# A change to a kernel

A Trainium2 kernel in raw Bass. Each change is traced through the code before it is run; then its result is given, and at the end why.

## The inputs

From the reference program:

~~~python
kernel_name = 'mk_adj_ffn_d1_adj_r2_56a2d4'
~~~

The reference program's inputs, by name, type and shape:

~~~text
x: float32 [8, 1024, 128]
adj: float32 [8, 1024, 1024]
nodemask: float32 [8, 1024]
L0_gnn_weight: float32 [5, 128, 128]
L0_gnn_w_ih: float32 [384, 128]
L0_gnn_w_hh: float32 [384, 128]
L0_gnn_b_ih: float32 [384]
L0_gnn_b_hh: float32 [384]
L0_ffn_Wr: float32 [128, 8]
L0_ffn_br: float32 [8]
L0_ffn_W1: float32 [8, 128, 256]
L0_ffn_b1: float32 [8, 256]
L0_ffn_W2: float32 [8, 256, 128]
L0_ffn_b2: float32 [8, 128]
L0_ffn_gamma: float32 [128]
L0_ffn_beta: float32 [128]
~~~

## The kernel

This version passes the check below. Parts that the changes do not touch are left out, as marked.

~~~python
from contextlib import ExitStack
import concourse.bass as bass
from concourse import mybir
ALU = mybir.AluOpType
ACT = mybir.ActivationFunctionType
F32 = mybir.dt.float32
F32R = mybir.dt.float32r
U8 = mybir.dt.uint8
U32 = mybir.dt.uint32
AX_X = mybir.AxisListType.X
P = 128
LN_EPS = 1e-5
TOP_K = 2
CAPACITY_FACTOR = 1.25
def exact(ap):
    return ap.bitcast(F32)
def build_gnn_ffn(nc, x, adj, nodemask, gnn_w, w_ih, w_hh, b_ih, b_hh, Wr, br, W1, b1, W2, b2, gamma, beta, out):
    B, N, D = x.shape
    LAYERS = gnn_w.shape[0]
    E, _, F = W1.shape
    KB = N // P
    HW = N // 2
    HK = KB // 2
    G = 3 * D
    PAIRS = B // 2
    SLOTS = 4
    S_PAIR = SLOTS * LAYERS
    LAST = LAYERS - 1
    CHUNKS = 2 * KB
    FB = F // P
    UNITS = 2 * TOP_K * FB
    CAPACITY = float(-(-B * N * 5 // (4 * E)))
    assert D == P and HW == 512 and CHUNKS == SLOTS * (LAYERS - 1) and FB == 2 and UNITS == 8 and PAIRS >= 2
    wc_dram = nc.dram_tensor("wc_dram", [LAYERS, P, 2 * G], F32, kind="Internal").ap()
    x1_dram = nc.dram_tensor("x1_dram", [B, N, D], F32, kind="Internal").ap()
    z_dram = nc.dram_tensor("z_dram", [B, N, D], F32, kind="Internal").ap()
    def batch(t, b):
        return t.rearrange("b (k p) d -> b p k d", p=P)[b]
    adj_rows = adj.rearrange("b i j -> (b i) j")
    with ExitStack() as whole:
        def alloc_in(stack, space):
            return lambda name, shape, dt=F32: stack.enter_context(space(name, shape, dt))
        def sem_in(stack):
            return lambda name: stack.enter_context(nc.semaphore(name))
        sb = alloc_in(whole, nc.sbuf_tensor)
        sem = sem_in(whole)
# ... lines 47 to 52 left out
        xn = [sb(f"xn{n}", [P, KB, D]) for n in range(2)]
# ... lines 54 to 64 left out
        def detach(eng):
            eng.sem_inc(waits_passed, 1)
        def token_stats(dve, blocks, src, stat6, mv, step_sem, step, done_sem):
            if not (isinstance(step, int) and step == 1):
                dve.wait_ge(done_sem, step - 1)
            for k in range(blocks):
                ins = nc.vector.bn_stats(stat6[:, k, :], src[:, k, :])
            ins.then_inc(step_sem, 1)
            dve.wait_ge(step_sem, step)
            detach(dve)
            for k in range(blocks):
                ins = nc.vector.bn_aggr(mv[:, k, :], stat6[:, k, :])
            ins.then_inc(done_sem, 1)
        def inverse_deviation(pool, mv, rstd, stats_sem, stats_count, step_sem, step, done_sem):
            pool.wait_ge(stats_sem, stats_count)
            detach(pool)
            blocks = mv.shape[1]
            nc.gpsimd.tensor_scalar(rstd[:, 0:blocks], mv[:, :, 1], LN_EPS, None, ALU.add).then_inc(step_sem, 1)
            pool.wait_ge(step_sem, step)
            nc.gpsimd.tensor_tensor(rstd[:, 0:blocks], rstd[:, 0:blocks], neg_half[:, 0:blocks], ALU.pow).then_inc(done_sem, 1)
        def norm_apply(pool, blocks, src, dst, mv, rstd, stats_sem, stats_count, step_sem, step, done_sem):
            pool.wait_ge(stats_sem, stats_count)
            detach(pool)
            nc.gpsimd.tensor_scalar(rstd[:, 0:blocks], mv[:, :, 1], LN_EPS, None, ALU.add).then_inc(step_sem, 1)
            pool.wait_ge(step_sem, step)
            nc.gpsimd.tensor_tensor(rstd[:, 0:blocks], rstd[:, 0:blocks], neg_half[:, 0:blocks], ALU.pow).then_inc(step_sem, 1)
            pool.wait_ge(step_sem, step + 1)
            detach(pool)
            for k in range(blocks):
                ins = nc.gpsimd.tensor_scalar(dst[:, k, :], src[:, k, :], mv[:, k, 0:1], rstd[:, k:k + 1],
                                              ALU.subtract, ALU.mult)
            ins.then_inc(done_sem, 1)
        with ExitStack() as phase1:
            sb = alloc_in(phase1, nc.sbuf_tensor)
# ... lines 99 to 121 left out
            rstd_first = sb("rstd_first", [P, KB])
# ... lines 123 to 131 left out
            def compare_first(c):
                nc.vector.tensor_scalar(a_mat[c // KB][:, c % KB, :], a_first[c % 6], 0.0, None, ALU.not_equal).then_inc(a_compared, 1)
            with ExitStack() as stage0:
                sb0, ps0, sem = alloc_in(stage0, nc.sbuf_tensor), alloc_in(stage0, nc.psum_tensor), sem_in(stage0)
# ... lines 136 to 138 left out
                mask_nat = sb0("mask_nat", [B * KB, P])
                wc_split = [w_cur[0][:], hT_hi[1][:, 0:2 * G], hT_lo[1][:, 0:2 * G]] + [a_mat[1][:, KB - k, 0:2 * G] for k in (2, 1)]
                ps_ih, ps_hh, ps_wt = ps0("ps_ih", [P, G]), ps0("ps_hh", [P, G]), ps0("ps_wt", [P, 2, 512])
                ps_mask = ps0("ps_mask", [P, B * KB])
                ps_wc = [ps0(f"ps_wc{i}", [P, G]) for i in range(2)]
                w_loaded, mask_loaded, bias_loaded = (sem(n) for n in ("w_loaded", "mask_loaded", "bias_loaded"))
                x_loaded = [sem(f"x_loaded{n}") for n in range(2)]
                transposed, turned, hi_done, wc_done, wc_lo_done, bias_added = (
                    sem(n) for n in ("transposed", "turned", "hi_done", "wc_done", "wc_lo_done", "bias_added"))
                block = stage0.enter_context(nc.Block())
                @block.sync
                def _(sp):
                    sp.dma_start(w_ih_nat[:], w_ih.rearrange("(g p) d -> p g d", p=P)).then_inc(w_loaded, 16)
                    sp.dma_start(w_hh_nat[:], w_hh.rearrange("(g p) d -> p g d", p=P)).then_inc(w_loaded, 16)
                    sp.dma_start(w_nat[:], gnn_w.rearrange("l d e -> d l e")).then_inc(w_loaded, 16)
                    for lane in range(2):
                        sp.dma_start(xn[lane][:], batch(x, lane)).then_inc(x_loaded[lane], 16)
                    for c in range(CHUNKS - 2):
                        if c >= 6:
                            sp.wait_ge(a_compared, c - 5)
                        sp.dma_start(a_first[c % 6], adj_rows[c * P:(c + 1) * P, :]).then_inc(first_loaded[c % 6], 16)
                @block.scalar
                def _(act):
                    act.dma_start(mask_nat[:], nodemask.rearrange("b (k p) -> (b k) p", p=P)).then_inc(mask_loaded, 16)
                    with nc.allow_non_contiguous_dma(reason="384 bias values, one per partition"):
                        act.dma_start(bias_ih[:], b_ih.rearrange("(g p) -> p g", p=P)).then_inc(bias_loaded, 16)
                        act.dma_start(bias_hh[:], b_hh.rearrange("(g p) -> p g", p=P)).then_inc(bias_loaded, 16)
                    act.wait_ge(transposed, 2)
                    nc.scalar.activation(w_hhT[:, 0:G], ps_hh[:], ACT.Copy).then_inc(hi_done, 1)
                    for n in range(LAYERS):
                        act.wait_ge(wc_done, n + 1)
                        nc.scalar.activation(wc_split[n][:, 0:G], ps_wc[n % 2][:], ACT.Copy).then_inc(hi_done, 1)
                        act.wait_ge(wc_lo_done, n + 1)
                        if n == 0:
                            nc.scalar.activation(w_cur[1][:], w_cur[0][:], ACT.Copy).then_inc(w_cur_loaded[1], 16)
                            act.sem_inc(w_cur_loaded[0], 16)
                        act.dma_start(wc_dram[n], exact(wc_split[n])).then_inc(wc_stored, 16)
                @block.gpsimd
                def _(pool):
                    nc.gpsimd.memset(ident[:], 0.0).then_inc(ident_zero, 1)
                    nc.gpsimd.memset(neg_half[:], -0.5).then_inc(consts_ready, 1)
                    nc.gpsimd.memset(ones[:], 1.0).then_inc(consts_ready, 1)
                    nc.gpsimd.memset(minus_ones[:], -1.0).then_inc(consts_ready, 1)
                    nc.gpsimd.iota(iota_e[:], pattern=[[1, E]], base=0, channel_multiplier=0,
                                   allow_small_or_imprecise_dtypes=True).then_inc(consts_ready, 1)
                    pool.wait_ge(ident_zero, 1)
                    nc.gpsimd.affine_select(out=ident[:], in_=ident[:], compare_op=ALU.not_equal, fill=1.0, base=0,
                                            pattern=[[-1, P]], channel_multiplier=1).then_inc(ident_ready, 1)
                    pool.wait_ge(consts_ready, 4)
                    inverse_deviation(pool, mv1[0], rstd_first, stats_done, 1, norm_step, 1, norm_step)
                    norm_apply(pool, KB, xn[1], xn[1], mv1[1], rstd, stats_done, 2, norm_step, 3, ln1_done[1])
                    pool.wait_ge(ln1_done[1], 1)
                @block.tensor
                def _(pe):
                    pe.wait_ge(ident_ready, 1)
                    pe.wait_ge(w_loaded, 48)
                    for g in range(3):
                        tr = nc.tensor.transpose(ps_ih[:, g * D:(g + 1) * D], w_ih_nat[:, g, :], ident[:])
                    tr.then_inc(transposed, 1)
                    for g in range(3):
                        tr = nc.tensor.transpose(ps_hh[:, g * D:(g + 1) * D], w_hh_nat[:, g, :], ident[:])
                    tr.then_inc(transposed, 1)
                    for n in range(LAYERS):
                        tr = nc.tensor.transpose(ps_wt[:, n // 4, n % 4 * D:(n % 4 + 1) * D], w_nat[:, n, :], ident[:])
                    tr.then_inc(transposed, 1)
                    pe.wait_ge(mask_loaded, 16)
                    nc.tensor.transpose(ps_mask[:], mask_nat[:], ident[0:B * KB, 0:B * KB]).then_inc(transposed, 1)
                    pe.wait_ge(turned, 3)
                    for n in range(LAYERS):
                        if n >= 2:
                            pe.wait_ge(wc_lo_done, n - 1)
                        nc.tensor.matmul(ps_wc[n % 2][:], w_T[:, n, :], w_ihT[:], start=True, stop=True).then_inc(wc_done, 1)
                @block.vector
                def _(dve):
                    def compare(c):
                        dve.wait_ge(first_loaded[c % 6], 16 * (c // 6 + 1))
                        compare_first(c)
                    dve.wait_ge(transposed, 1)
                    nc.vector.tensor_copy(w_ihT[:], ps_ih[:]).then_inc(turned, 1)
                    dve.wait_ge(transposed, 3)
                    nc.vector.tensor_copy(w_T[:, 0:4, :], ps_wt[:, 0, :].rearrange("p (l d) -> p l d", d=D)).then_inc(turned, 1)
                    nc.vector.tensor_copy(w_T[:, 4, :], ps_wt[:, 1, 0:D]).then_inc(turned, 1)
                    for lane in range(2):
                        dve.wait_ge(x_loaded[lane], 16)
                        token_stats(dve, KB, xn[lane], stat6, mv1[lane], stats_step, lane + 1, stats_done)
                    compare(0)
                    for n in range(LAYERS):
                        dve.wait_ge(hi_done, 2 + n)
                        nc.vector.tensor_tensor(wc_split[n][:, G:2 * G], ps_wc[n % 2][:], exact(wc_split[n][:, 0:G]),
                                                ALU.subtract).then_inc(wc_lo_done, 1)
                        if n == 0:
                            dve.wait_ge(norm_step, 2)
                        for k in range(2 * n, min(2 * n + 2, KB)):
                            ins = nc.vector.tensor_scalar(xn[0][:, k, :], xn[0][:, k, :], mv1[0][:, k, 0:1], rstd_first[:, k:k + 1],
                                                          ALU.subtract, ALU.mult)
                        if n == 3:
                            ins.then_inc(ln1_done[0], 1)
                        compare(n + 1)
                    for c in range(LAYERS + 1, KB):
                        compare(c)
                    dve.wait_ge(hi_done, 1)
                    nc.vector.tensor_tensor(w_hhT[:, G:2 * G], ps_hh[:], exact(w_hhT[:, 0:G]), ALU.subtract).then_inc(turned, 1)
                    dve.wait_ge(transposed, 4)
                    nc.vector.tensor_copy(mask_tok[:], ps_mask[:]).then_inc(turned, 1)
                    dve.wait_ge(bias_loaded, 32)
                    nc.vector.tensor_tensor(bias_rz[:], bias_ih[:, 0:2], bias_hh[:, 0:2], ALU.add).then_inc(bias_added, 1)
            with ExitStack() as stage1:
                ps1, sem = alloc_in(stage1, nc.psum_tensor), sem_in(stage1)
                ps_agg = [ps1(f"ps_agg{h}", [P, HW]) for h in range(2)]
                ps_t = [ps1(f"ps_t{h}", [P, HW]) for h in range(2)]
                ps_r, ps_z, ps_hn, ps_in = (ps1(n, [P, HW]) for n in ("ps_r", "ps_z", "ps_hn", "ps_in"))
# ... lines 250 to 265 left out
                def half(h):
                    return slice(h * HW, (h + 1) * HW)
                def hblocks(h):
                    return slice(h * HK, (h + 1) * HK)
                def flat(ap):
                    return ap.rearrange("p k d -> p (k d)")
                def before(q):
                    return (q - 1) % SLOTS // 2, (q - 1) % 2
                @block.sync
                def _(sp):
                    def chunk(p, l, q):
                        c = CHUNKS * (p + 1) + SLOTS * (l - 1) + q
                        sp.wait_ge(a_compared, c - 1)
                        sp.dma_start(a_raw[:, q % 2], adj_rows[bass.ds(c * P, P), :]).then_inc(a_raw_loaded[q % 2], 16)
                    def weights(lane, layer, slots_done):
                        sp.wait_ge(z_mm, slots_done)
                        sp.dma_start(exact(w_cur[lane][:]), wc_dram[layer]).then_inc(w_cur_loaded[lane], 16)
                    def pair(p, last):
                        if not last:
                            for lane in range(2):
                                sp.wait_ge(hT_ready[lane], 2 * LAYERS * p + 2)
                                detach(sp)
                                sp.wait_ge(nat_ready, S_PAIR * p + 2 + 2 * lane)
                                sp.dma_start(xn[lane][:], batch(x, 2 * p + 2 + lane)).then_inc(xn_loaded[lane], 16)
                        weights(0, 1, S_PAIR * p + 2)
                        with sp.Fori(1, LAST) as l:
                            if not last:
                                chunk(p, l, 0)
                                chunk(p, l, 1)
                            weights(1, l, S_PAIR * p + SLOTS * l)
                            if not last:
                                chunk(p, l, 2)
                                chunk(p, l, 3)
                            weights(0, l + 1, S_PAIR * p + SLOTS * l + 2)
                        if not last:
                            chunk(p, LAST, 0)
                            chunk(p, LAST, 1)
                        weights(1, LAST, S_PAIR * p + SLOTS * LAST)
                        if not last:
                            chunk(p, LAST, 2)
                            chunk(p, LAST, 3)
                            weights(0, 0, S_PAIR * p + SLOTS * LAST + 2)
                            weights(1, 0, S_PAIR * (p + 1))
                    for c in range(CHUNKS - 2, CHUNKS):
                        sp.wait_ge(a_compared, c - 5)
                        sp.dma_start(a_first[c % 6], adj_rows[c * P:(c + 1) * P, :]).then_inc(first_loaded[c % 6], 16)
                    for dst, src in ((Wr_sb[:], Wr), (br_row[:], br.rearrange("(o e) -> o e", o=1)), (b1_sb[:], b1), (b2_sb[:], b2),
                                     (gb_row[:, 0, :], gamma.rearrange("(o d) -> o d", o=1)),
                                     (gb_row[:, 1, :], beta.rearrange("(o d) -> o d", o=1))):
                        sp.dma_start(dst, src).then_inc(params_loaded, 16)
                    sp.wait_ge(wc_stored, 16 * LAYERS)
                    with sp.Fori(0, PAIRS - 1) as p:
                        pair(p, False)
                    pair(PAIRS - 1, True)
                    for lane in range(2):
                        sp.wait_ge(x1_done, 4 * (PAIRS - 1) + 2 * lane + 2)
                        sp.dma_start(batch(x1_dram, B - 2 + lane), xbuf[lane][:]).then_inc(x_last_stored, 16)
                    sp.wait_ge(x_last_stored, 32)
                @block.gpsimd
                def _(pool):
                    def norm_out(p, lane, number):
                        b = 2 * p + lane
                        pool.wait_ge(x1_done, 2 * b + 2)
                        detach(pool)
                        pool.dma_start(batch(x1_dram, b), xbuf[lane][:]).then_inc(x1z_stored, 16)
                        norm_apply(pool, KB, xbuf[lane], z_nat, mv2[lane], rstd, stats_done, number + 1,
                                   norm_step, 2 * number + 1, ln2_done)
                        pool.wait_ge(ln2_done, b + 1)
                        detach(pool)
                        pool.dma_start(batch(z_dram, b), z_nat[:]).then_inc(x1z_stored, 16)
                        nc.gpsimd.tensor_tensor(z_fold[:], z_nat[:, 0:HK, :], z_nat[:, HK:KB, :], ALU.add).then_inc(fold_step, 1)
                        pool.wait_ge(fold_step, 3 * b + 1)
                        nc.gpsimd.tensor_tensor(z_fold[:, 0:2, :], z_fold[:, 0:2, :], z_fold[:, 2:4, :], ALU.add).then_inc(fold_step, 1)
                        pool.wait_ge(fold_step, 3 * b + 2)
                        nc.gpsimd.tensor_tensor(zsum[:, b, :], z_fold[:, 0, :], z_fold[:, 1, :], ALU.add).then_inc(fold_step, 1)
                        pool.wait_ge(x1z_stored, 32 * b + 32)
                        pool.wait_ge(fold_step, 3 * b + 3)
                        pool.dma_start(xbuf[lane][:], batch(x, b + 2)).then_inc(xbuf_loaded[lane], 16)
                    pool.wait_ge(first_loaded[(CHUNKS - 1) % 6], 16 * ((CHUNKS - 1) // 6 + 1))
                    for lane in range(2):
                        pool.dma_start(xbuf[lane][:], batch(x, lane)).then_inc(xbuf_loaded[lane], 16)
                    with pool.Fori(0, PAIRS - 1) as p:
                        for lane in range(2):
                            number = 4 * p + 2 + lane
                            norm_apply(pool, KB, xn[lane], xn[lane], mv1[lane], rstd, stats_done, number + 1,
                                       norm_step, 2 * number + 1, ln1_done[lane])
                            pool.wait_ge(ln1_done[lane], p + 2)
                        for lane in range(2):
                            norm_out(p, lane, 4 * p + 4 + lane)
                    pool.wait_ge(params_loaded, 96)
                    nc.gpsimd.tensor_scalar(Wr_sb[:], Wr_sb[:], 1.0 / N, None, ALU.mult).then_inc(wr_scaled, 1)
                    for n in range(4):
                        lane, h = n // 2, n % 2
                        inverse_deviation(pool, mv2[lane][:, hblocks(h), :], rstd_last[lane][:, hblocks(h)], last_stats, n + 1,
                                          last_step, 3 * n + 1, last_step)
                        pool.wait_ge(last_step, 3 * n + 2)
                        nc.gpsimd.tensor_tensor(mean_rstd[lane][:, hblocks(h)], mv2[lane][:, hblocks(h), 0],
                                                rstd_last[lane][:, hblocks(h)], ALU.mult).then_inc(last_step, 1)
                @block.tensor
                def _(pe):
                    def x_to_features(lane, h):
                        for k in range(HK):
                            tr = nc.tensor.transpose(ps_t[h][:, k * P:(k + 1) * P], xn[lane][:, h * HK + k, :], ident[:])
                        tr.then_inc(xt_done, 1)
# ... lines 370 to 498 left out
                    def new_x_tokens(lane, h):
                        nc.scalar.activation(nat_hi[lane][:, hblocks(h), :], xn[lane][:, hblocks(h), :],
                                             ACT.Copy).then_inc(nat_hi_done, 1)
                    def new_x_features(lane, h, number):
                        act.wait_ge(xt_done, number + 1)
                        nc.scalar.activation(hT[lane][:, half(h)], ps_t[h][:], ACT.Copy).then_inc(hT_hi_done[lane], 1)
                        nc.scalar.activation(hT_hi[lane][:, half(h)], ps_t[h][:], ACT.Copy).then_inc(hT_hi_done[lane], 1)
# ... lines 506 to 572 left out
                def _(dve):
                    def new_x_tokens(lane, h):
                        nc.vector.tensor_tensor(nat_lo[lane][:, hblocks(h), :], xn[lane][:, hblocks(h), :],
                                                exact(nat_hi[lane][:, hblocks(h), :]), ALU.subtract).then_inc(nat_ready, 1)
                    def new_x_features(lane, h, n):
                        dve.wait_ge(hT_hi_done[lane], 2 * n + 2)
                        nc.vector.tensor_tensor(hT_lo[lane][:, half(h)], ps_t[h][:], exact(hT_hi[lane][:, half(h)]),
                                                ALU.subtract).then_inc(hT_ready[lane], 1)
# ... lines 581 to 590 left out
                    def compare(p, l, n):
                        dve.wait_ge(a_raw_loaded[n % 2], 16 * (KB * p + 2 * (l - 1) + n // 2 + 1))
                        nc.vector.tensor_scalar(a_next[:, SLOTS * (l - 1) + n, :], a_raw[:, n % 2], 0.0, None,
                                                ALU.not_equal).then_inc(a_compared, 1)
# ... lines 595 to 599 left out
                    def slot(p, l, q, edge="", last=False):
# ... lines 601 to 648 left out
                        dve.wait_ge(n_act, s + 1)
                        nc.vector.tensor_tensor(diff[:], hT[lane][:, half(h)], cand[h][:], ALU.subtract).then_inc(diff_done, 1)
                        dve.wait_ge(z_act, s + 1)
                        dve.wait_ge(diff_done, s + 1)
                        nc.vector.tensor_tensor(gate_z[h][:], gate_z[h][:], diff[:], ALU.mult).then_inc(zd_done, 1)
                        dve.wait_ge(zd_done, s + 1)
                        nc.vector.tensor_tensor(hT[lane][:, half(h)], cand[h][:], gate_z[h][:], ALU.add).then_inc(h_done, 1)
                        if edge == "head" and q < 2:
                            new_x_features(1, h, 2 * t + h)
                        if edge == "tail" and q >= 2 and not last:
                            new_x_features(0, h, 2 * t + 2 + h)
                        if edge != "tail":
                            n = 2 * t + 2 + h
                            dve.wait_ge(hT_hi_done[lane], 2 * n + 2)
                            nc.vector.tensor_tensor(hT_lo[lane][:, half(h)], hT[lane][:, half(h)], exact(hT_hi[lane][:, half(h)]),
                                                    ALU.subtract).then_inc(hT_ready[lane], 1)
                    def pair(p, last):
                        slot(p, 0, 2, "", last)
# ... lines 667 to 677 left out
                    for c in range(KB, CHUNKS):
                        if c == CHUNKS - 2:
                            dve.wait_ge(wc_stored, 16 * LAYERS)
                        dve.wait_ge(first_loaded[c % 6], 16 * (c // 6 + 1))
                        compare_first(c)
                        if c == KB + 3:
                            dve.wait_ge(agg_hi_done, 1)
                            nc.vector.tensor_tensor(agg_lo[0][:], ps_agg[0][:], exact(agg_hi[0][:]), ALU.subtract).then_inc(agg_split, 1)
                    for h in range(2):
                        dve.wait_ge(nat_hi_done, h + 3)
# ... lines 688 to 703 left out
                    nc.vector.tensor_reduce(sumT[:, B - 2:B], ps_agg[0][:, 0:2 * (KB + 1)].rearrange("p (l c) -> p l c", c=KB + 1),
                                            AX_X, ALU.add).then_inc(sums_copied, 1)
        with ExitStack() as phase2:
            sb, ps, sem = alloc_in(phase2, nc.sbuf_tensor), alloc_in(phase2, nc.psum_tensor), sem_in(phase2)
            C = B * TOP_K
# ... lines 709 to 726 left out
            gamma_all, beta_all = sb("gamma_all", [P, D]), sb("beta_all", [P, D])
# ... lines 728 to 740 left out
            z_last_stored = sem("z_last_stored")
            ps_l1 = [ps(f"ps_l1_{i}", [P, HW]) for i in range(4)]
            ps_y = [ps(f"ps_y{h}", [P, HW]) for h in range(2)]
            ps_zt, ps_yt = ps("ps_zt", [P, HW]), ps("ps_yt", [P, HW])
            w_raw_loaded = [sem(f"w_raw_loaded{i}") for i in range(2)]
            w1_hi_done, w2_hi_done, w1_split, w2_split = (sem(n) for n in ("w1_hi_done", "w2_hi_done", "w1_split", "w2_split"))
            zt_done, zt_hi_done, zt_split = sem("zt_done"), sem("zt_hi_done"), sem("zt_split")
            l1_done, gelu_done, g_hi_done, g_split = (
                sem(n) for n in ("l1_done", "gelu_done", "g_hi_done", "g_split"))
            y_mm, y_copied, yt_done, res_added, res_step, res_stats = (
                sem(n) for n in ("y_mm", "y_copied", "yt_done", "res_added", "res_step", "res_stats"))
            out_step, rstd_done, out_normed, x_beta = (sem(n) for n in ("out_step", "rstd_done", "out_normed", "x_beta"))
            out_stored = [sem(f"out_stored{h}") for h in range(2)]
            ps_logits, ps_load, ps_rows, ps_t8 = (ps_l1[i] for i in range(4))
            ps_sel, ps_bc = ps_y
            block = phase2.enter_context(nc.Block())
            def number(bt):
                return 2 * bt[0] + bt[1]
            def following(bt):
                return (bt[0], 1) if bt[1] == 0 else (bt[0] + 1, 0)
            def previous(bt):
                return (bt[0] - 1, 1) if bt[1] == 0 else (bt[0], 0)
            def is_first(bt):
                return isinstance(bt[0], int) and bt == (0, 0)
            def ahead(bt, u, n):
                return (bt, u + n) if u + n < UNITS else (following(bt), u + n - UNITS)
            def half(h):
                return slice(h * HW, (h + 1) * HW)
            def hblocks(h):
                return slice(h * HK, (h + 1) * HK)
            LAST_BATCH = (B // 2 - 1, 1)
            def steps(eng, step):
                def round_(bt, last=False):
                    for u in range(1, UNITS):
                        step(bt, u, last)
                    if not last:
                        step(following(bt), 0, False)
                step((0, 0), 0, False)
                round_((0, 0))
                with eng.Fori(0, B // 2 - 1) as i:
                    round_((i, 1))
                    round_((i + 1, 0))
                round_(LAST_BATCH, True)
            @block.sync
            def _(sp):
                def gather(bt):
                    i, parity = bt
                    for k in range(TOP_K):
                        e = sp.value_load(expert_row[0:1, bass.ds(k * B + number(bt), 1)], min_val=0, max_val=E - 1)
                        sp.dma_start(w_raw[parity][:, k, 0:F], W1[e]).then_inc(w_raw_loaded[parity], 16)
                        sp.dma_start(w_raw[parity][:, k, F:2 * F].rearrange("p (c d) -> p c d", d=D),
                                     W2.rearrange("e (c p) d -> e p c d", p=P)[e]).then_inc(w_raw_loaded[parity], 16)
                def refill(bt):
                    i, parity = bt
                    sp.wait_ge(w1_split, 2 * number(bt) + 2)
                    detach(sp)
                    sp.wait_ge(w2_split, 2 * number(bt) + 2)
                    gather((i + 1, parity))
                    sp.wait_ge(zt_done, 2 * number(bt) + 2)
                    sp.dma_start(z_in[parity][:], batch(z_dram, number(bt) + 2)).then_inc(z_in_loaded[parity], 16)
                def store(bt, h):
                    sp.wait_ge(out_step, 3 * (2 * number(bt) + h) + 3)
                    sp.dma_start(batch(out, number(bt))[:, hblocks(h), :], res[h][:]).then_inc(out_stored[h], 16)
                def residuals(bt):
                    parity = bt[1]
                    sp.dma_start(z_res[parity][:], batch(z_dram, number(bt) + 2)).then_inc(z_res_loaded[parity], 16)
                    sp.dma_start(x_res[parity][:], batch(x1_dram, number(bt) + 2)).then_inc(x_res_loaded[parity], 16)
                sp.dma_start(z_in[0][:], batch(z_dram, 0)).then_inc(z_in_loaded[0], 16)
                for h in range(2):
                    sp.sem_inc(out_stored[h], 16)
                sp.wait_ge(dve_step, 14)
                gather((0, 0))
                sp.dma_start(z_in[1][:], batch(z_dram, 1)).then_inc(z_in_loaded[1], 16)
                gather((0, 1))
                for i in range(2):
                    sp.dma_start(z_res[i][:], batch(z_dram, i)).then_inc(z_res_loaded[i], 16)
                    sp.dma_start(x_res[i][:], batch(x1_dram, i)).then_inc(x_res_loaded[i], 16)
                for n in (1, 0):
                    sp.wait_ge(z_last_done[n], 1)
                    sp.dma_start(batch(z_dram, B - 2 + n), xn[n][:]).then_inc(z_last_stored, 16)
                refill((0, 0))
                refill((0, 1))
                sp.wait_ge(z_last_stored, 32)
                with sp.Fori(0, B // 2 - 2) as i:
                    for parity in range(2):
                        store((i, parity), 0)
                        refill((i + 1, parity))
                        store((i, parity), 1)
                        residuals((i, parity))
                for i in range(B // 2 - 2, B // 2):
                    for parity in range(2):
                        store((i, parity), 0)
                        store((i, parity), 1)
                        if i < B // 2 - 1:
                            residuals((i, parity))
                for h in range(2):
                    sp.wait_ge(out_stored[h], 16 * B + 16)
            @block.gpsimd
            def _(pool):
                def split_first_weights(bt):
                    parity = bt[1]
                    for k in range(TOP_K):
                        pool.wait_ge(w1_hi_done, 2 * number(bt) + k + 1)
                        nc.gpsimd.tensor_tensor(w_lo[parity][:, k, 0:F], w_raw[parity][:, k, 0:F], exact(w_hi[parity][:, k, 0:F]),
                                                ALU.subtract).then_inc(w1_split, 1)
                def add_beta(bt, h):
                    i, parity = bt
                    x_half = x_res[parity][:, hblocks(h), :]
                    pool.wait_ge(x_res_loaded[parity], 16 * i + 16)
                    nc.gpsimd.tensor_tensor(x_half, x_half, beta_all[:].unsqueeze(1).to_broadcast([P, HK, D]), ALU.add).then_inc(x_beta, 1)
                def deviations(bt, h):
                    n = 2 * number(bt) + h
                    inverse_deviation(pool, mvb[h], rstdb[h], res_stats, n + 1, out_step, 3 * n + 1, rstd_done)
                def finish(bt, h):
                    n = 2 * number(bt) + h
                    pool.wait_ge(out_normed, n + 1)
                    nc.gpsimd.tensor_tensor(res[h][:], res[h][:], gamma_all[:].unsqueeze(1).to_broadcast([P, HK, D]), ALU.mult).then_inc(out_step, 1)
                    pool.wait_ge(out_step, 3 * n + 2)
                    pool.wait_ge(x_beta, n + 1)
                    nc.gpsimd.tensor_tensor(res[h][:], res[h][:], x_res[bt[1]][:, hblocks(h), :], ALU.add).then_inc(out_step, 1)
                for k in range(KB):
                    ins = nc.gpsimd.tensor_scalar(xn[0][:, k, :], xbuf[0][:, k, :], mv2[0][:, k, 0:1], rstd_last[0][:, k:k + 1],
                                                  ALU.subtract, ALU.mult)
                ins.then_inc(z_last_done[0], 1)
                split_first_weights((0, 0))
                split_first_weights((0, 1))
                def whole_half(bt, h):
                    add_beta(bt, h)
                    deviations(bt, h)
                    finish(bt, h)
                with pool.Fori(0, B // 2 - 1) as i:
                    for parity in range(2):
                        whole_half((i, parity), 0)
                        split_first_weights((i + 1, parity))
                        whole_half((i, parity), 1)
                for h in range(2):
                    whole_half((B // 2 - 1, 0), h)
                for h in range(2):
                    add_beta(LAST_BATCH, h)
                deviations(LAST_BATCH, 0)
                finish(LAST_BATCH, 0)
                deviations(LAST_BATCH, 1)
            @block.tensor
            def _(pe):
                def tokens_to_features(bt, h):
                    n = 2 * number(bt) + h
                    pe.wait_ge(z_in_loaded[bt[1]], 16 * bt[0] + 16)
                    if not (isinstance(n, int) and n == 0):
                        pe.wait_ge(zt_split, n)
                    for k in range(HK):
                        tr = nc.tensor.transpose(ps_zt[:, k * P:(k + 1) * P], z_in[bt[1]][:, h * HK + k, :], ident[:])
                    tr.then_inc(zt_done, 1)
                def features_to_tokens(bt, h):
                    n = 2 * number(bt) + h
# ... lines 895 to 911 left out
                def second_product(bt, u):
# ... lines 913 to 920 left out
                    if u % 4 == 3:
                        mm.then_inc(y_mm, 1)
                def step(bt, u, last):
                    if not (last and u + 3 >= UNITS):
                        first_product(*ahead(bt, u, 3))
                    second_product(bt, u)
                    if u == 1 and not is_first(bt):
                        features_to_tokens(previous(bt), 1)
                    if u in (1, 5) and not last:
                        tokens_to_features(following(bt), u // 4)
                    if u == 5:
                        features_to_tokens(bt, 0)
# ... lines 933 to 960 left out
            def _(act):
                def round_tokens(bt, h):
                    act.wait_ge(zt_done, 2 * number(bt) + h + 1)
                    nc.scalar.activation(zT_hi[:, half(h)], ps_zt[:], ACT.Copy).then_inc(zt_hi_done, 1)
                def copy_mixture(bt, h):
                    act.wait_ge(y_mm, 2 * number(bt) + h + 1)
# ... lines 967 to 969 left out
                def activate(bt, u):
                    k, f = u // 2 % 2, u % 2
                    U = UNITS * number(bt) + u
# ... lines 973 to 976 left out
                    act.wait_ge(gelu_done, U + 1)
                    nc.scalar.activation(g_hi[u % 4][:], act_out[u % 4][:], ACT.Copy).then_inc(g_hi_done, 1)
                def round_first_weights(bt, k):
                    i, parity = bt
                    if k == 0:
                        act.wait_ge(w_raw_loaded[parity], 32 * TOP_K * i + 32 * TOP_K)
                        if not (isinstance(i, int) and number(bt) <= 1):
                            act.wait_ge(y_mm, 2 * (number(bt) - 1))
                            detach(act)
                    nc.scalar.activation(w_hi[parity][:, k, 0:F], w_raw[parity][:, k, 0:F], ACT.Copy).then_inc(w1_hi_done, 1)
                def round_second_weights(bt, k):
                    parity = bt[1]
                    nc.scalar.activation(w_hi[parity][:, k, F:2 * F], w_raw[parity][:, k, F:2 * F], ACT.Copy,
                                         scale=top_w_all[:, bass.ds(k * B + number(bt), 1)]).then_inc(w2_hi_done, 1)
                def step(bt, u, last):
                    if not (last and u + 2 >= UNITS):
                        activate(*ahead(bt, u, 2))
                    if u == 0 and not is_first(bt):
                        copy_mixture(previous(bt), 1)
                    if u in (1, 2) and not last:
                        round_first_weights(following(bt), u - 1)
                        round_second_weights(following(bt), u - 1)
                    if u in (2, 6) and not last:
                        round_tokens(following(bt), u // 4)
                    if u == 4:
                        copy_mixture(bt, 0)
# ... lines 1003 to 1022 left out
            def _(dve):
                def split_tokens(bt, h):
                    dve.wait_ge(zt_hi_done, 2 * number(bt) + h + 1)
                    nc.vector.tensor_tensor(zT_lo[:, half(h)], ps_zt[:], exact(zT_hi[:, half(h)]), ALU.subtract).then_inc(zt_split, 1)
                def split_second_weights(bt, k):
                    parity = bt[1]
                    dve.wait_ge(w2_hi_done, 2 * number(bt) + k + 1)
                    detach(dve)
                    nc.vector.scalar_tensor_tensor(w_lo[parity][:, k, F:2 * F], w_raw[parity][:, k, F:2 * F],
                                                   top_w_all[:, bass.ds(k * B + number(bt), 1)],
                                                   exact(w_hi[parity][:, k, F:2 * F]), ALU.mult, ALU.subtract).then_inc(w2_split, 1)
                def split_activations(bt, u):
                    dve.wait_ge(g_hi_done, UNITS * number(bt) + u + 1)
                    nc.vector.tensor_tensor(g_lo[u % 4][:], act_out[u % 4][:], exact(g_hi[u % 4][:]), ALU.subtract).then_inc(g_split, 1)
                def add_residual(bt, h):
                    i, parity = bt
                    n = 2 * number(bt) + h
                    dve.wait_ge(yt_done, n + 1)
                    dve.wait_ge(z_res_loaded[parity], 16 * i + 16)
                    dve.wait_ge(out_stored[h], 16 * number(bt) + 16)
                    nc.vector.tensor_tensor(res[h][:], ps_yt[:].rearrange("p (k d) -> p k d", d=D), z_res[parity][:, hblocks(h), :],
                                            ALU.add).then_inc(res_added, 1)
                    dve.wait_ge(res_added, n + 1)
                    token_stats(dve, HK, res[h], stat6b, mvb[h], res_step, n + 1, res_stats)
                def apply_norm(bt, h):
                    n = 2 * number(bt) + h
                    dve.wait_ge(rstd_done, n + 1)
                    detach(dve)
                    for k in range(HK):
                        ins = nc.vector.tensor_scalar(res[h][:, k, :], res[h][:, k, :], mvb[h][:, k, 0:1], rstdb[h][:, k:k + 1],
                                                      ALU.subtract, ALU.mult)
                    ins.then_inc(out_normed, 1)
                def step(bt, u, last):
                    if not (last and u + 2 >= UNITS):
                        split_activations(*ahead(bt, u, 2))
                    if u == 0 and not is_first(bt):
                        apply_norm(previous(bt), 0)
                    if u in (2, 6) and not last:
                        split_tokens(following(bt), u // 4)
                    if u == 2 and not is_first(bt):
                        add_residual(previous(bt), 1)
                    if u == 4 and not is_first(bt):
                        apply_norm(previous(bt), 1)
                    if u in (3, 4) and not last:
                        split_second_weights(following(bt), u - 3)
                    if u == 6:
                        add_residual(bt, 0)
                def step_done(ins, n):
                    ins.then_inc(dve_step, 1)
                    dve.wait_ge(dve_step, n)
                def last_z(blocks):
                    for k in blocks:
                        ins = nc.vector.tensor_scalar(xn[1][:, k, :], xbuf[1][:, k, :], mv2[1][:, k, 0:1], rstd_last[1][:, k:k + 1],
                                                      ALU.subtract, ALU.mult)
                    return ins
                dve.wait_ge(pe_step, 1)
                step_done(nc.vector.tensor_reduce(logit_max[:, 0:1], ps_logits[0:B, 0:E], AX_X, ALU.max, negate=True), 1)
                last_z(range(0, 2))
                dve.wait_ge(act_step, 1)
# ... lines 1082 to 1115 left out
                dve.wait_ge(pe_step, 6)
                nc.vector.tensor_copy(b1_sel[:].rearrange("p f c -> p (f c)"), ps_sel[:, 0:FB * C])
                nc.vector.tensor_copy(b2_mix[:], ps_sel[:, FB * C:FB * C + B])
                nc.vector.tensor_copy(top_w_all[:], ps_bc[:, 0:C])
                nc.vector.tensor_copy(gamma_all[:], ps_bc[:, 256:384])
                step_done(nc.vector.tensor_copy(beta_all[:], ps_bc[:, 384:512]), 23)
                split_activations((0, 0), 0)
                for k in range(TOP_K):
                    split_second_weights((0, 0), k)
                split_tokens((0, 0), 1)
                split_activations((0, 0), 1)
                steps(dve, step)
                apply_norm(LAST_BATCH, 0)
                add_residual(LAST_BATCH, 1)
                dve.wait_ge(out_step, 3 * (2 * B - 1) + 1)
                for k in range(HK):
                    ins = nc.vector.scalar_tensor_tensor(res[1][:, k, :], res[1][:, k, :], mvb[1][:, k, 0:1], gamma_all[:],
                                                         ALU.subtract, ALU.mult)
                ins.then_inc(out_step, 1)
                dve.wait_ge(rstd_done, 2 * B)
                dve.wait_ge(out_step, 3 * (2 * B - 1) + 2)
                dve.wait_ge(x_beta, 2 * B)
                for k in range(HK):
                    ins = nc.vector.scalar_tensor_tensor(res[1][:, k, :], res[1][:, k, :], rstdb[1][:, k:k + 1],
                                                         x_res[1][:, HK + k, :], ALU.mult, ALU.add)
                ins.then_inc(out_step, 1)
_INS = ["x", "adj", "nodemask", "L0_gnn_weight", "L0_gnn_w_ih", "L0_gnn_w_hh", "L0_gnn_b_ih", "L0_gnn_b_hh", "L0_ffn_Wr",
        "L0_ffn_br", "L0_ffn_W1", "L0_ffn_b1", "L0_ffn_W2", "L0_ffn_b2", "L0_ffn_gamma", "L0_ffn_beta"]
def kernel(**inputs):
    import numpy as _np
    import concourse.bacc as _bacc
    from concourse import mybir as _mybir
    from concourse.bass_utils import run_bass_kernel_spmd as _run
    nc = _bacc.Bacc("TRN2", target_bir_lowering=False, num_devices=1)
    arrays, args = {}, []
    for name in _INS:
        a = _np.ascontiguousarray(inputs[name])
        arrays[f"in_{name}_dram"] = a
        args.append(nc.dram_tensor(f"in_{name}_dram", a.shape, _mybir.dt.from_np(a.dtype), kind="ExternalInput").ap())
    args.append(nc.dram_tensor("out_dram", inputs["x"].shape, F32, kind="ExternalOutput").ap())
    build_gnn_ffn(nc, *args)
    return _run(nc, [arrays], core_ids=[0]).results[0]["out_dram"]
~~~

## The check

Each version is built for the chip and then run in the instruction-level simulator with its race detector on. The run must end, and the outputs must be finite and agree with the reference within bounds. A version can fail by a data race, a semaphore race, a deadlock, NaN or inf, wrong values, a read of memory that it has not written, or a refusal by the build. The simulator fills memory that was never written with NaN and refuses most reads of bytes that still belong to an earlier tile.

## Change 1, to the kernel above

~~~diff
--- before.py
+++ after.py
@@ -148,11 +148,11 @@
                 block = stage0.enter_context(nc.Block())
                 @block.sync
                 def _(sp):
+                    sp.dma_start(xn[0][:], batch(x, 0)).then_inc(x_loaded[0], 16)
                     sp.dma_start(w_ih_nat[:], w_ih.rearrange("(g p) d -> p g d", p=P)).then_inc(w_loaded, 16)
                     sp.dma_start(w_hh_nat[:], w_hh.rearrange("(g p) d -> p g d", p=P)).then_inc(w_loaded, 16)
                     sp.dma_start(w_nat[:], gnn_w.rearrange("l d e -> d l e")).then_inc(w_loaded, 16)
-                    for lane in range(2):
-                        sp.dma_start(xn[lane][:], batch(x, lane)).then_inc(x_loaded[lane], 16)
+                    sp.dma_start(xn[1][:], batch(x, 1)).then_inc(x_loaded[1], 16)
                     for c in range(CHUNKS - 2):
                         if c >= 6:
                             sp.wait_ge(a_compared, c - 5)
@@ -163,7 +163,11 @@
                     with nc.allow_non_contiguous_dma(reason="384 bias values, one per partition"):
                         act.dma_start(bias_ih[:], b_ih.rearrange("(g p) -> p g", p=P)).then_inc(bias_loaded, 16)
                         act.dma_start(bias_hh[:], b_hh.rearrange("(g p) -> p g", p=P)).then_inc(bias_loaded, 16)
-                    act.wait_ge(transposed, 2)
+                    act.wait_ge(transposed, 1)
+                    nc.scalar.activation(w_ihT[:], ps_ih[:], ACT.Copy).then_inc(turned, 1)
+                    act.wait_ge(transposed, 3)
+                    nc.scalar.activation(w_T[:, 0:4, :], ps_wt[:, 0, :].rearrange("p (l d) -> p l d", d=D), ACT.Copy).then_inc(turned, 1)
+                    nc.scalar.activation(w_T[:, 4, :], ps_wt[:, 1, 0:D], ACT.Copy).then_inc(turned, 1)
                     nc.scalar.activation(w_hhT[:, 0:G], ps_hh[:], ACT.Copy).then_inc(hi_done, 1)
                     for n in range(LAYERS):
                         act.wait_ge(wc_done, n + 1)
@@ -213,28 +217,20 @@
                     def compare(c):
                         dve.wait_ge(first_loaded[c % 6], 16 * (c // 6 + 1))
                         compare_first(c)
-                    dve.wait_ge(transposed, 1)
-                    nc.vector.tensor_copy(w_ihT[:], ps_ih[:]).then_inc(turned, 1)
-                    dve.wait_ge(transposed, 3)
-                    nc.vector.tensor_copy(w_T[:, 0:4, :], ps_wt[:, 0, :].rearrange("p (l d) -> p l d", d=D)).then_inc(turned, 1)
-                    nc.vector.tensor_copy(w_T[:, 4, :], ps_wt[:, 1, 0:D]).then_inc(turned, 1)
                     for lane in range(2):
                         dve.wait_ge(x_loaded[lane], 16)
                         token_stats(dve, KB, xn[lane], stat6, mv1[lane], stats_step, lane + 1, stats_done)
-                    compare(0)
+                    dve.wait_ge(norm_step, 2)
+                    for k in range(KB):
+                        ins = nc.vector.tensor_scalar(xn[0][:, k, :], xn[0][:, k, :], mv1[0][:, k, 0:1], rstd_first[:, k:k + 1],
+                                                      ALU.subtract, ALU.mult)
+                    ins.then_inc(ln1_done[0], 1)
                     for n in range(LAYERS):
+                        compare(n)
                         dve.wait_ge(hi_done, 2 + n)
                         nc.vector.tensor_tensor(wc_split[n][:, G:2 * G], ps_wc[n % 2][:], exact(wc_split[n][:, 0:G]),
                                                 ALU.subtract).then_inc(wc_lo_done, 1)
-                        if n == 0:
-                            dve.wait_ge(norm_step, 2)
-                        for k in range(2 * n, min(2 * n + 2, KB)):
-                            ins = nc.vector.tensor_scalar(xn[0][:, k, :], xn[0][:, k, :], mv1[0][:, k, 0:1], rstd_first[:, k:k + 1],
-                                                          ALU.subtract, ALU.mult)
-                        if n == 3:
-                            ins.then_inc(ln1_done[0], 1)
-                        compare(n + 1)
-                    for c in range(LAYERS + 1, KB):
+                    for c in range(LAYERS, KB):
                         compare(c)
                     dve.wait_ge(hi_done, 1)
                     nc.vector.tensor_tensor(w_hhT[:, G:2 * G], ps_hh[:], exact(w_hhT[:, 0:G]), ALU.subtract).then_inc(turned, 1)
@@ -750,6 +746,7 @@
             y_mm, y_copied, yt_done, res_added, res_step, res_stats = (
                 sem(n) for n in ("y_mm", "y_copied", "yt_done", "res_added", "res_step", "res_stats"))
             out_step, rstd_done, out_normed, x_beta = (sem(n) for n in ("out_step", "rstd_done", "out_normed", "x_beta"))
+            last_out = sem("last_out")
             out_stored = [sem(f"out_stored{h}") for h in range(2)]
             ps_logits, ps_load, ps_rows, ps_t8 = (ps_l1[i] for i in range(4))
             ps_sel, ps_bc = ps_y
@@ -829,10 +826,15 @@
                         residuals((i, parity))
                 for i in range(B // 2 - 2, B // 2):
                     for parity in range(2):
+                        if (i, parity) == LAST_BATCH:
+                            continue
                         store((i, parity), 0)
                         store((i, parity), 1)
                         if i < B // 2 - 1:
                             residuals((i, parity))
+                for h in range(2):
+                    sp.wait_ge(last_out, h + 1)
+                    sp.dma_start(batch(out, B - 1)[:, hblocks(h), :], res[h][:]).then_inc(out_stored[h], 16)
                 for h in range(2):
                     sp.wait_ge(out_stored[h], 16 * B + 16)
             @block.gpsimd
@@ -877,9 +879,8 @@
                     whole_half((B // 2 - 1, 0), h)
                 for h in range(2):
                     add_beta(LAST_BATCH, h)
-                deviations(LAST_BATCH, 0)
-                finish(LAST_BATCH, 0)
-                deviations(LAST_BATCH, 1)
+                for h in range(2):
+                    deviations(LAST_BATCH, h)
             @block.tensor
             def _(pe):
                 def tokens_to_features(bt, h):
@@ -1053,20 +1054,20 @@
                                                       ALU.subtract, ALU.mult)
                     ins.then_inc(out_normed, 1)
                 def step(bt, u, last):
+                    if u in (3, 7) and not last:
+                        split_tokens(following(bt), u // 4)
                     if not (last and u + 2 >= UNITS):
                         split_activations(*ahead(bt, u, 2))
+                    if u in (3, 4) and not last:
+                        split_second_weights(following(bt), u - 3)
+                    if u == 6 and not last:
+                        add_residual(bt, 0)
+                    if u == 2 and not is_first(bt):
+                        add_residual(previous(bt), 1)
                     if u == 0 and not is_first(bt):
                         apply_norm(previous(bt), 0)
-                    if u in (2, 6) and not last:
-                        split_tokens(following(bt), u // 4)
-                    if u == 2 and not is_first(bt):
-                        add_residual(previous(bt), 1)
                     if u == 4 and not is_first(bt):
                         apply_norm(previous(bt), 1)
-                    if u in (3, 4) and not last:
-                        split_second_weights(following(bt), u - 3)
-                    if u == 6:
-                        add_residual(bt, 0)
                 def step_done(ins, n):
                     ins.then_inc(dve_step, 1)
                     dve.wait_ge(dve_step, n)
@@ -1125,20 +1126,23 @@
                 split_tokens((0, 0), 1)
                 split_activations((0, 0), 1)
                 steps(dve, step)
-                apply_norm(LAST_BATCH, 0)
-                add_residual(LAST_BATCH, 1)
-                dve.wait_ge(out_step, 3 * (2 * B - 1) + 1)
-                for k in range(HK):
-                    ins = nc.vector.scalar_tensor_tensor(res[1][:, k, :], res[1][:, k, :], mvb[1][:, k, 0:1], gamma_all[:],
-                                                         ALU.subtract, ALU.mult)
-                ins.then_inc(out_step, 1)
-                dve.wait_ge(rstd_done, 2 * B)
-                dve.wait_ge(out_step, 3 * (2 * B - 1) + 2)
-                dve.wait_ge(x_beta, 2 * B)
-                for k in range(HK):
-                    ins = nc.vector.scalar_tensor_tensor(res[1][:, k, :], res[1][:, k, :], rstdb[1][:, k:k + 1],
-                                                         x_res[1][:, HK + k, :], ALU.mult, ALU.add)
-                ins.then_inc(out_step, 1)
+                n = 2 * number(LAST_BATCH)
+                for h in range(2):
+                    add_residual(LAST_BATCH, h)
+                for h in range(2):
+                    dve.wait_ge(res_stats, n + h + 1)
+                    for k in range(HK):
+                        ins = nc.vector.scalar_tensor_tensor(res[h][:, k, :], res[h][:, k, :], mvb[h][:, k, 0:1], gamma_all[:],
+                                                             ALU.subtract, ALU.mult)
+                    ins.then_inc(out_normed, 1)
+                for h in range(2):
+                    dve.wait_ge(rstd_done, n + h + 1)
+                    dve.wait_ge(out_normed, n + h + 1)
+                    dve.wait_ge(x_beta, n + h + 1)
+                    for k in range(HK):
+                        ins = nc.vector.scalar_tensor_tensor(res[h][:, k, :], res[h][:, k, :], rstdb[h][:, k:k + 1],
+                                                             x_res[1][:, h * HK + k, :], ALU.mult, ALU.add)
+                    ins.then_inc(last_out, 1)
 _INS = ["x", "adj", "nodemask", "L0_gnn_weight", "L0_gnn_w_ih", "L0_gnn_w_hh", "L0_gnn_b_ih", "L0_gnn_b_hh", "L0_ffn_Wr",
         "L0_ffn_br", "L0_ffn_W1", "L0_ffn_b1", "L0_ffn_W2", "L0_ffn_b2", "L0_ffn_gamma", "L0_ffn_beta"]
 def kernel(**inputs):
~~~

### Trace

1. Hunks, in the diff's order.
   - Stage 0 sync: the load of `xn[0]` moves to the front; same semaphore `x_loaded[0]`.
   - Stage 0 scalar: the copies `ps_ih`→`w_ihT` and `ps_wt`→`w_T` move here, with three `turned` increments.
   - Stage 0 vector: those copies go, normalisation of `xn[0]` becomes one run of `KB` blocks, compares shift by one.
   - Phase 2: new semaphore `last_out`.
   - Sync tail: `LAST_BATCH` is skipped, two stores wait on `last_out`.
   - Gpsimd tail: `finish(LAST_BATCH, 0)` goes; `deviations` runs for h = 0, 1.
   - Vector `step`: `split_tokens` goes to u = 3, 7; the others are reordered; `add_residual(bt, 0)` only when not last.
   - Vector tail: rewritten on `out_normed`, `rstd_done`, `x_beta`, `last_out`.

2. Load order. Each load has its own destination and `x_loaded[lane]` reaches 16 once. PE still waits `w_loaded` 48, the sum of three. Nothing depends on queue position.

3. Are the scalar copies legal and ordered? ScalarE may read PSUM and write SBUF. `ps_ih` is read after `transposed` 1, `ps_wt` and `ps_hh` after 3. PE writes `ps_hh` while ACT reads `ps_ih`, as DVE read it before, so the bank pairing with a PE write is the same. PE waits `turned` 3, and ACT supplies exactly 3.

4. Can DVE's `turned` increments meet PE's wait instead? DVE adds its fourth and fifth after the loop that waits `hi_done` up to 6. With LAYERS = 5, `hi_done` 6 needs `wc_done` 5, so PE has passed `turned` 3. No semaphore race.

5. Does stage 0 cycle? ACT: `turned` 1..3, `hi_done` 1, then n = 0 waits `wc_done` 1, gives `hi_done` 2. DVE at n = 0: `compare(0)`, `hi_done` 2, `wc_lo_done` 1. PE at n = 2 waits `wc_lo_done` 1. At n = 4 DVE waits `hi_done` 6, given by ACT after `wc_done` 5. The chain moves forward throughout.

6. Normalisation of `xn[0]`. `norm_step` 2 comes from `inverse_deviation(..., stats_done, 1, norm_step, 1, norm_step)`, which needs only `stats_done` 1. DVE has issued both statistics runs by then. `rstd_first` is apart from the `rstd` that Pool uses for lane 1. `ln1_done[0]` still receives one increment.

7. Compares. The loop now covers c = 0..4, then `range(LAYERS, KB)` covers 5..7: eight, as before. Sync at c = 6 waits `a_compared` 1, at c = 13 waits 8. Both arrive.

8. The reordered `step`. For h = 0: PE transposes at u = 1, ACT rounds at u = 2, DVE splits at u = 3. PE first touches the following batch's unit 0 with `first_product` at its step 5; its body is left out. DVE's steps before 3 need activations up to unit 4, whose product PE issues at step 1. For h = 1: PE step 5 waits `zt_split`, given at DVE step 3; ACT u = 6, DVE u = 7, and the next transposition waits for it. No loop closes back, and `ps_zt` keeps its guard `pe.wait_ge(zt_split, n)`.

9. `add_residual` in the last round. Skipping it at u = 6 leaves `res_added` for n = 2B−2 to the tail, where `for h in range(2): add_residual(LAST_BATCH, h)` supplies it before asking for `yt_done` 2B. `features_to_tokens` is partly left out, but the order h = 0 then h = 1 is the one it had.

10. Sync tail counts. `out_stored[h]` starts at 16 and gets 16 per batch: B−1 through `store` plus one new, so 16·B + 16. That agrees with the final wait, if both new stores are issued. They need `last_out` 1 and 2.

11. `out_normed` in the tail. `apply_norm` runs for every half up to batch B−2, giving 2B−2. The tail adds two: 2B−1 and 2B, which match `n + h + 1` with n = 2B−2. `x_beta` reaches 2B by the two `add_beta` calls.

12. What does `out_step` stand at for Pool? Each whole half gives three: one as `step_sem` in `deviations`, two in `finish`. After batches 0..B−2 it is 3·(2B−2) = 6B−6.
    - `deviations(LAST_BATCH, 0)`: n = 2B−2, increment to 6B−5, wait for 3n+1 = 6B−5. Met. `rstd_done` reaches 2B−1.
    - `deviations(LAST_BATCH, 1)`: n = 2B−1, its `tensor_scalar` increments to 6B−4, then `pool.wait_ge(step_sem, step)` asks for 3·(2B−1)+1 = 6B−2.
    Two are missing.

13. Can someone else supply the two? Before the change `finish(LAST_BATCH, 0)` gave them: 6B−5 + 2 + 1 = 6B−2, exact. Now `finish` is gone for that half. The DVE tail formerly gave `out_step` increments too, but in the new one the two passes increment `out_normed` and `last_out` only. The unchanged old counts (`store` waits for 3n+3) balance with the printed increments alone, so the left-out lines add none without letting stores run early. With any B, say 8: the semaphore stops at 44 and the wait asks for 46.

14. Consequence. Pool never issues the `pow` for half 1, so `rstd_done` stays at 2B−1. DVE's h = 1 pass waits at `dve.wait_ge(rstd_done, n + h + 1)` = 2B for ever. `last_out` stays 1, and sync hangs at `sp.wait_ge(last_out, 2)`. Half 0 does finish: its `rstd_done`, `out_normed` and `x_beta` values all arrive.

15. Anything earlier? The reads of `res[h]` and `mvb[h]` in the tail follow `res_stats`. The second pass over `res[h]` waits `out_normed`. `rstdb[0]` is rewritten by Pool only after `res_stats` 2B−1, which DVE gives after `apply_norm(previous(bt), 0)`; that use is long past. No race shows ahead of the stall.

16. Weighing. The stage 0 moves and the reordered steps hold by their counts. The stall in Pool's last `deviations` is certain on every schedule, since two increments of `out_step` have no source. The forecast is a deadlock near the end of phase 2.

Verdict before the run: it deadlocks (chance of passing: 2 in 100).

### Result

The version deadlocked.

~~~text
DeadlockException: Deadlock detected!
simulate(): machine quiescent with 6 timeline(s) still parked — deadlock:
  The program has branches, so an instruction said to be still to come may never run.
  Core 0: PL is stuck at I-4151 (TensorTensor, kernel.py:84): out_step (Sem204) is 44 and must be >= 46. Everything found on this core that adds to it has run; PL I-4149 (TensorScalarPtr, kernel.py:82) is the last in program order.
  Core 0: ACT is stuck at I-5471 (EventSemaphore, just after kernel.py:969): barrier_Pool_Activation_PE_DVE_SP_release (Sem97) is 0 and must be >= 1. PL I-5480 (EventSemaphore) would add 4, but comes 4 instructions after I-4151, where PL is stuck.
  Core 0: DVE is stuck at I-5460 (EventSemaphore, just before kernel.py:1143): rstd_done (Sem205) is 15 and must be >= 16. PL I-4151 (TensorTensor, kernel.py:84) would add 1, but PL is stuck at it.
  Core 0: PE is stuck at I-5473 (EventSemaphore, just after kernel.py:900): barrier_Pool_Activation_PE_DVE_SP_release (Sem97) is 0 and must be >= 1. PL I-5480 (EventSemaphore) would add 4, but comes 4 instructions after I-4151, where PL is stuck.
  Core 0: SP is stuck at I-3968 (DMACopy, kernel.py:837): last_out (Sem208) is 1 and must be >= 2. DVE I-5464 (TensorScalarPtr, kernel.py:1143) would add 1, but comes 4 instructions after I-5460, where DVE is stuck.
~~~

## Trying a fix

Step 12 found it: with B = 8, Pool's last `deviations` leaves `out_step` at 44 and asks for 46, the PL line; DVE, SP, ACT and PE follow. The repair can ask for 43 and 44 there, since the removed `finish` has no work left to count.

~~~diff
--- before.py
+++ after.py
@@ -881,5 +881,5 @@
                     add_beta(LAST_BATCH, h)
                 for h in range(2):
-                    deviations(LAST_BATCH, h)
+                    inverse_deviation(pool, mvb[h], rstdb[h], res_stats, 2 * B - 1 + h, out_step, 6 * B - 5 + h, rstd_done)
             @block.tensor
             def _(pe):
~~~

Pool now asks for 43 and then 44, each the value its own `tensor_scalar` brings, so `rstd_done` reaches 16, `last_out` 2 and each `out_stored` 144. The store waits on `out_step` end at 42 and are untouched. The remaining risk is what the stall hid: the second half's final pass and store, and the comparison of values after the reordered steps. By their counts and arithmetic both look sound. Chance of passing: 93 in 100.

The patched version passed the check.

The run confirms that the counts 43 and 44 end the stall and that the second half's pass, its store and the values hold; the patched version was not run on a chip. The patch cures the fault: Pool still waits for its own `tensor_scalar`. It gives up no overlap and no part of the change. A semaphore of their own for these last two waits would also do. The reordered hunks passed only together, so none is proven alone.

## Why change 1 failed

The rule that decides the case comes from the code and the message: a wait must not ask for more than its increments supply. `deviations` passes `3 * n + 1`, which assumes that every earlier half gave three increments. Before the change that assumption held for the last half too. A chip would hang too: the count has no other source, and the Trainium skill's page on debugging hangs names unsatisfiable semaphore waits as a cause. The chip was not run.

The trace in hindsight. The forecast of a deadlock was right. Step 12 decided it, and step 14's chain matches the message. Step 13 excluded another source partly by inference about left-out lines; the message settles that, since everything found that adds to `out_step` had run. Steps 8 and 9 leaned on the partly left-out `first_product` and `features_to_tokens`; the patched version, which keeps those reorderings, passed the simulator.

To carry over. When a call that increments a shared semaphore is removed, recompute every later wait on that semaphore, above all one whose target is a closed formula such as `3 * n + 1`, including waits inside helpers that the change leaves alone.
